# A change to a kernel

A Trainium2 kernel in Tile for eight cores. Each change is traced through the code before it is run; then its result is given, and at the end why.

## The kernel

This version passes the check below.

~~~python
from contextlib import ExitStack
import concourse.bass as bass
import concourse.tile as tile
from concourse import mybir
from concourse.replica_groups import PhysicalAddress, logical_to_physical_core_id
from concourse.kernels.custom_comms.operand import get_peer_info
from concourse.dve_ops import TENSOR_TENSOR_REDUCE_ADD_MAX, TENSOR_TENSOR_REDUCE_MULT_MAX
BF = mybir.dt.bfloat16
F16 = mybir.dt.float16
F32 = mybir.dt.float32
U8 = mybir.dt.uint8
ALU = mybir.AluOpType
ACT = mybir.ActivationFunctionType
AX = mybir.AxisListType
ALL = [list(range(8))]
MAGIC = 1536.0
def input_shard_spec():
    q4 = ("core_b", "hbm")
    all8 = ("core_a", "core_b", "hbm")
    return {
        "x": ("core_a", None, None),
        "ctx_4096": ("core_a", None, None),
        "L0_attn_conv_w": (q4, None),
        "L0_attn_conv_b": (q4,),
        "L0_attn_Wx": (None, q4),
        "L0_attn_Wdt": (q4, None),
        "L0_attn_dt_bias": (q4,),
        "L0_attn_A": (q4, None),
        "L0_attn_D_param": (q4,),
        "L0_attn_W_out": (all8, None),
        "L0_ffn_w_gate": (all8, None),
        "L0_ffn_w_up": (all8, None),
        "L0_ffn_w_down": (all8, None),
    }
def peers(arm):
    rank = arm.logical % 8
    chip = [PhysicalAddress.from_phys(logical_to_physical_core_id(arm.logical - rank + r, arm.node_id_4), node_id=arm.node_id_4)
            for r in range(8)]
    return rank, chip, lambda a, b: get_peer_info(chip[a], chip[b]).peer_dma_mask
def to_rank0(tc, cc, sem, dst, src):
    for arm in tc.SwitchCoreId([mybir.EngineType.Pool], n=128):
        rank, chip, mask = peers(arm)
        cc.remote_dma(dst[:, rank], src, remote_sem=sem, pid=chip[0].pnc, routing_id=chip[0].rid, dma_engine_mask=mask(rank, 0))
        if rank == 0:
            cc.wait_inc(sem, sum(bin(mask(r, 0)).count("1") for r in range(8)), acquire=[dst])
def to_batch(tc, cc, sem, dst, src):
    for arm in tc.SwitchCoreId([mybir.EngineType.Pool], n=128):
        rank, chip, mask = peers(arm)
        others = [rank ^ i for i in (3, 2, 1)]
        for i, to in enumerate(others):
            cc.remote_dma(dst[:, i], src, remote_sem=sem, pid=chip[to].pnc, routing_id=chip[to].rid, dma_engine_mask=mask(rank, to))
        cc.wait_inc(sem, sum(bin(mask(r, rank)).count("1") for r in others), acquire=[dst])
def swap_in_batch(tc, cc, sem, dst, src):
    for arm in tc.SwitchCoreId([mybir.EngineType.Pool], n=128):
        rank, chip, mask = peers(arm)
        others = [rank ^ i for i in (3, 2, 1)]
        for to in others:
            cc.remote_dma(dst[:, rank], src[:, to], remote_sem=sem, pid=chip[to].pnc, routing_id=chip[to].rid, dma_engine_mask=mask(rank, to))
        cc.wait_inc(sem, sum(bin(mask(r, rank)).count("1") for r in others), acquire=[dst])
def kernel(tc: tile.TileContext, ins: dict, outs: list) -> None:
    nc = tc.nc
    V, S, G, T = nc.vector, nc.scalar, nc.gpsimd, nc.tensor
    out = outs[0]
    pid = nc.partition_id()
    q = pid % 4
    b4 = (pid // 4) * 4
    es = ExitStack()
    P = es.enter_context(tc.sbuf_pool(name="P", bufs=1))
    X_es, O_es, SC_es, PRE_es = ExitStack(), ExitStack(), ExitStack(), ExitStack()
    XP = X_es.enter_context(tc.sbuf_pool(name="XP", bufs=1, side="right"))
    DR = es.enter_context(tc.tile_pool(name="DR", bufs=1, space=bass.MemoryType.DRAM))
    psY = es.enter_context(tc.psum_pool(name="psY", bufs=2))
    psT = es.enter_context(tc.psum_pool(name="psT", bufs=2))
    PSA_es, PSB_es = ExitStack(), ExitStack()
    psa = [PSA_es.enter_context(tc.psum_pool(name="psA", bufs=4))]
    def bank(shape=(128, 512), dt=F32):
        return psa[0].tile(list(shape), dt, name="bank")
    def ybank():
        return psY.tile([128, 512], F32, name="ybank")
    def tbank(dt=BF):
        return psT.tile([128, 1024], dt, name="tbank")
    def bcast(stream, dst, src, pattern="R p f -> S p R f", kind="repeat"):
        with tc.collective(replica_groups=ALL, shared_outs=[dst], sems=1, stream=stream) as cc:
            inc = cc.remote_dma_broadcast_einops(dst, src, remote_sem=cc.sems[0], **{kind: pattern})
            cc.wait_inc(cc.sems[0], inc, acquire=[dst])
    ident = P.tile([128, 128], BF, name="ident")
    ident16 = P.tile([128, 128], F16, name="ident16")
    ones = P.tile([128, 128], BF, name="ones")
    mhalf = P.tile([128, 8], F32, name="mhalf")
    nmagic = P.tile([128, 1], F32, name="nmagic")
    pmagic = P.tile([128, 1], F32, name="pmagic")
    qs_b = P.tile([128, 4], BF, name="qs_b")
    qs = P.tile([128, 4], F32, name="qs")
    qinv = P.tile([128, 4], F32, name="qinv")
    nzp = P.tile([128, 2], F32, name="nzp")
    s12 = P.tile([128, 1], F32, name="s12")
    s11 = P.tile([128, 1], F32, name="s11")
    A_sb = P.tile([128, 4, 16], F32, name="A_sb")
    vecs = P.tile([128, 12], F32, name="vecs")
    diagD = P.tile([128, 4, 128], BF, name="diagD")
    wdtT = P.tile([64, 4, 128], BF, name="wdtT")
    dtT = P.tile([64, 512], BF, name="dtT")
    bcn = P.tile([128, 4, 32], BF, name="bcn")
    CT = P.tile([16, 512], BF, name="CT")
    u = P.tile([128, 4, 512], BF, name="u")
    gate = P.tile([128, 4, 512], BF, name="gate")
    xo = P.tile([128, 1024], BF, name="xo")
    yrecv = [P.tile([128, 8, 128], BF, name=f"yrecv{c}") for c in range(4)]
    ys = [P.tile([128, 2, 512], BF, name=f"ys{i}") for i in range(2)]
    snds = {}
    def new_snd(tag):
        snds[tag] = P.tile([128, 2816], BF, name="snd_" + tag, tag="snd", bufs=2)
    ctxq = XP.tile([128, 8, 1024], BF, name="ctxq")
    V.memset(ones[:], 1.0)
    V.memset(mhalf[:], -0.5)
    for y in ys:
        V.memset(y[:], 0.0)
    V.memset(nmagic[:], -MAGIC)
    V.memset(pmagic[:], MAGIC)
    G.affine_select(out=ident[:], in_=ones[:], compare_op=ALU.is_equal, fill=0.0, base=0,
                    pattern=[[-1, 128]], channel_multiplier=1)
    S.preload_act_table_set("silu_and_others")
    PE_E, ACT_E, DVE_E, POOL_E, SP_E = (mybir.EngineType.PE, mybir.EngineType.Activation, mybir.EngineType.DVE,
                                        mybir.EngineType.Pool, mybir.EngineType.SP)
    def keep_warm(n, ps=None):
        ps = bank()[:] if ps is None else ps
        for _ in range(n):
            m = T.matmul(ps.rearrange("p (a t) -> p a t", a=4), ones[:], ones[:].unsqueeze(1).to_broadcast([128, 4, 128]), start=True, stop=True)
        return m
    RW_es, P2_es = ExitStack(), ExitStack()
    RW = RW_es.enter_context(tc.sbuf_pool(name="RW", bufs=1, side="right"))
    raw_g = RW.tile([128, 3, 1024], BF, name="raw_g", tag="gd", bufs=1)
    raw_u = RW.tile([128, 3, 1024], BF, name="raw_u")
    R2 = P2_es.enter_context(tc.sbuf_pool(name="PRE2", bufs=1, side="right"))
    xT = R2.tile([128, 8, 512], BF, name="xT")
    wTg = R2.tile([128, 4, 8, 128], BF, name="wTg")
    raw_o = R2.tile([128, 2048], BF, name="raw_o")
    craw67 = [R2.tile([128, 1024], BF, name=f"craw{k}") for k in (6, 7)]
    R = PRE_es.enter_context(tc.sbuf_pool(name="PRE", bufs=1))
    x_sb = R.tile([128, 4, 1024], BF, name="x_sb")
    xns = [R.tile([128, 1024], BF, name=f"xn{i}") for i in range(4)]
    dconv = R.tile([128, 2, 4, 128], BF, name="dconv")
    up = [R.tile([128, 516], BF, name=f"up{c}") for c in range(4)]
    wi = [R.tile([128, 1024], BF, name=f"wi{c}") for c in range(8)]
    wT = [R.tile([128, 8, 128], BF, name=f"wT{c}") for c in range(4)]
    craw = [R.tile([128, 1024], BF, name=f"craw{k}") for k in range(6)] + craw67
    acc = [R.tile([128, 512], F32, name=f"acc{c}") for c in range(2)]
    ms_all = tc.manual_schedule(engines={PE_E, ACT_E, DVE_E, POOL_E, SP_E})
    ms_all.__enter__()
    x, W_in, ctx = ins["x"], ins["L0_attn_W_in"], ins["ctx_4096"]
    def load_x(j):
        nc.sync.dma_start(out=x_sb[:, j, :], in_=x[0, j * 128:(j + 1) * 128, :])
    def load_wi(c):
        row = (c // 4) * 2048 + (c % 4) * 128
        nc.sync.dma_start(out=wi[c][:], in_=W_in[bass.ds(q * 512 + row, 128), :])
    def load_ctx(k):
        nc.sync.dma_start(out=craw[k][:], in_=ctx[0, k * 128:(k + 1) * 128, :])
    def load_gu(raw, nm):
        nc.sync.dma_start(out=raw[:, 0:2, :], in_=ins[nm][0:256, :].rearrange("(i p) k -> p i k", p=128))
        nc.sync.dma_start(out=raw[0:88, 2, :], in_=ins[nm][256:344, :])
    cw_b = R.tile([128, 4, 4], BF, name="cw_b")
    vec_b = R.tile([12, 128], BF, name="vec_b")
    wx_b = R.tile([96, 512], BF, name="wx_b")
    wdt_b = R.tile([128, 4, 64], BF, name="wdt_b")
    A_b = R.tile([128, 4, 16], BF, name="A_b")
    bcw_b = R.tile([128, 32], BF, name="bcw_b")
    dtw_b = R.tile([64, 1], BF, name="dtw_b")
    for i in range(2):
        nc.sync.dma_start(out=x_sb[:, 0, i * 512:(i + 1) * 512], in_=x[0, 0:128, i * 512:(i + 1) * 512])
    for j in range(1, 3):
        load_x(j)
    load_wi(0)
    load_x(3)
    for c in range(1, 4):
        load_wi(c)
    nc.gpsimd.dma_start(out=cw_b[:], in_=ins["L0_attn_conv_w"].ap().rearrange("(c p) k -> p c k", p=128))
    nc.gpsimd.dma_start(out=vec_b[0:4, :], in_=ins["L0_attn_conv_b"].ap().rearrange("(c p) -> c p", p=128))
    nc.gpsimd.dma_start(out=vec_b[4:8, :], in_=ins["L0_attn_dt_bias"].ap().rearrange("(c p) -> c p", p=128))
    nc.gpsimd.dma_start(out=vec_b[8:12, :], in_=ins["L0_attn_D_param"].ap().rearrange("(c p) -> c p", p=128))
    for i, nm in enumerate(("x1_scale", "x1_zp", "x2_scale", "x2_zp")):
        nc.sync.dma_start(out=qs_b[:, i:i + 1], in_=ins["L0_xattn_" + nm][:].partition_broadcast(128))
    nc.sync.dma_start(out=wx_b[:], in_=ins["L0_attn_Wx"][:, :])
    load_ctx(0)
    load_gu(raw_g, "L0_ffn_w_gate")
    load_ctx(1)
    load_ctx(2)
    load_gu(raw_u, "L0_ffn_w_up")
    for c in range(4, 8):
        load_wi(c)
    load_ctx(3)
    load_ctx(4)
    nc.sync.dma_start(out=wdt_b[:], in_=ins["L0_attn_Wdt"].ap().rearrange("(c p) r -> p c r", p=128))
    nc.sync.dma_start(out=dtw_b[:], in_=ins["L0_attn_dt_ln_w"].ap().rearrange("(r o) -> r o", o=1))
    nc.sync.dma_start(out=bcw_b[:, 0:16], in_=ins["L0_attn_b_ln_w"][:].partition_broadcast(128))
    nc.sync.dma_start(out=bcw_b[:, 16:32], in_=ins["L0_attn_c_ln_w"][:].partition_broadcast(128))
    nc.sync.dma_start(out=A_b[:], in_=ins["L0_attn_A"].ap().rearrange("(c p) n -> p c n", p=128))
    load_ctx(5)
    def pow_rs(mv, pool, tag, s2=None):
        ve = pool.tile([128, 1], F32, name="ve" + tag)
        if s2 is None:
            V.tensor_scalar(ve[:], mv[:, 1:2], 1e-5, None, op0=ALU.add)
        else:
            V.tensor_scalar(ve[:], mv[:, 1:2], 1e-5, s2, op0=ALU.add, op1=ALU.mult)
        rs = pool.tile([128, 1], F32, name="rs" + tag)
        G.tensor_tensor(rs[:], ve[:], mhalf[:, 0:1], op=ALU.pow)
        return rs
    lst = [R.tile([128, 2, 6], F32, name=f"stx{j}") for j in range(4)]
    lmv = [R.tile([128, 2], F32, name=f"mvx{j}") for j in range(4)]
    lrs = [None] * 4
    a1 = R.tile([128, 4], F32, name="a1")
    def bn(j, i):
        V.bn_stats(lst[j][:, i, :], x_sb[:, j, i * 512:(i + 1) * 512])
    def fin(j):
        V.bn_aggr(lmv[j][:], lst[j][:])
        lrs[j] = pow_rs(lmv[j], R, f"x{j}")
    def norm_x(j):
        if j == 2:
            V.tensor_scalar(xns[j][:], x_sb[:, j, :], a1[:, 1:2], lrs[j][:], op0=ALU.add, op1=ALU.mult)
        else:
            V.tensor_scalar(xns[j][:], x_sb[:, j, :], lmv[j][:, 0:1], lrs[j][:], op0=ALU.subtract, op1=ALU.mult)
    def t_x(j, eng):
        pt = psY.tile([128, 1024], BF, name="ybank")
        for k in range(8):
            T.transpose(pt[:, k * 128:(k + 1) * 128], xns[j][:, k * 128:(k + 1) * 128], ident[:])
        return lambda: eng(xT[:, :, j * 128:(j + 1) * 128], pt[:].rearrange("p (k t) -> p k t", k=8))
    def t_wi(c, eng):
        pt = tbank()
        for k in range(8):
            T.transpose(pt[:, k * 128:(k + 1) * 128], wi[c][:, k * 128:(k + 1) * 128], ident[:])
        dst = wT[c][:] if c < 4 else wTg[:, c - 4, :, :]
        return lambda: eng(dst.rearrange("p k t -> p (k t)"), pt[:])
    pin = {}
    def inproj(c, hf):
        if hf == 0:
            pin[c] = bank()
        for k in range(8):
            T.matmul(pin[c][:, hf * 256:(hf + 1) * 256], wT[c][:, k, :], xT[:, k, hf * 256:(hf + 1) * 256],
                     start=(k == 0), stop=(k == 7))
    def evac_up(c, a=0, b=512):
        S.copy(up[c][:, 4 + a:4 + b], pin[c][:, a:b])
    def conv_s(c, a):
        S.activation(acc[c][:, a:a + 256], up[c][:, 1 + a:257 + a], ACT.Copy, scale=cw[:, c, 0:1])
    def conv_v(c, a, k):
        o = acc[c][:, a:a + 256]
        V.scalar_tensor_tensor(o, up[c][:, 1 + k + a:257 + k + a], cw[:, c, k:k + 1], o, op0=ALU.mult, op1=ALU.add)
    def absmax(am, i, p, w):
        V.tensor_reduce(am[0:w, i:i + 1], p, axis=AX.X, op=ALU.max, apply_absolute_value=True)
    def scale_fin(am, n, w, tag):
        if n > 1:
            V.tensor_reduce(am[0:w, n:n + 1], am[0:w, 0:n], axis=AX.X, op=ALU.max)
        a = am[0:w, n:n + 1] if n > 1 else am[0:w, 0:1]
        sw = RW.tile([128, 1], F32, name="sw" + tag)
        V.tensor_scalar(sw[0:w, :], a, 1.0 / 127.0, 1e-8, op0=ALU.mult, op1=ALU.max)
        iw = RW.tile([128, 1], F32, name="iw" + tag)
        V.reciprocal(iw[0:w, :], sw[0:w, :])
        return sw, iw
    GU = ((0, 128), (128, 128), (256, 88))
    DCH = ((0, 1024), (1024, 2048), (2048, 2752))
    am_g = [RW.tile([128, 1], F32, name=f"amg{i}") for i in range(3)]
    am_d = RW.tile([128, 8], F32, name="amd")
    scales = {}
    def absmax_gu(raw, am, i):
        absmax(am[i], 0, raw[0:GU[i][1], i, :], GU[i][1])
    t16 = {}
    am_at = (0, 4, 2)
    am_h = RW.tile([128, 6], F32, name="amh")
    G.memset(am_h[:], 0.0)
    def amu_half(i):
        V.tensor_reduce(am_h[:, i:i + 1], raw_u[:, i // 2, i % 2 * 512:i % 2 * 512 + 512], axis=AX.X, op=ALU.max,
                        apply_absolute_value=True)
    def amu2_half(i):
        V.tensor_reduce(am_h[0:88, 2 + i:3 + i], raw_u[0:88, 2, i * 512:i * 512 + 512], axis=AX.X, op=ALU.max,
                        apply_absolute_value=True)
    def amu1_half(i):
        V.tensor_reduce(am_h[:, 4 + i:5 + i], raw_u[:, 1, i * 512:i * 512 + 512], axis=AX.X, op=ALU.max,
                        apply_absolute_value=True)
    for c in range(4):
        V.memset(up[c][:, 0:4], 0.0)
    keep_warm(12)
    S.activation(xns[2][:], x_sb[:, 2, :], ACT.Copy, accum_out=a1[:, 0:1])
    bn(0, 0)
    bn(0, 1)
    fin(0)
    bn(1, 0)
    bn(1, 1)
    G.tensor_scalar(a1[:, 1:2], a1[:, 0:1], -1.0 / 1024, 0.0, op0=ALU.mult, op1=ALU.add)
    fin(1)
    norm_x(0)
    cw = R.tile([128, 2, 4], F32, name="cw")
    V.tensor_copy(cw[:], cw_b[:, 0:2, :])
    S.activation(xns[2][:], x_sb[:, 2, :], ACT.Square, bias=a1[:, 1:2], accum_out=a1[:, 2:3])
    norm_x(1)
    V.tensor_scalar(a1[:, 3:4], a1[:, 2:3], 1.0 / 1024, 1e-5, op0=ALU.mult, op1=ALU.add)
    lrs[2] = R.tile([128, 1], F32, name="rsx2")
    G.tensor_tensor(lrs[2][:], a1[:, 3:4], mhalf[:, 0:1], op=ALU.pow)
    t_wi(0, S.copy)()
    keep_warm(1)
    t_x(0, V.tensor_copy)()
    t_x(1, V.tensor_copy)()
    t_wi(1, S.copy)()
    t_wi(2, S.copy)()
    norm_x(2)
    bn(3, 0)
    bn(3, 1)
    fin(3)
    G.affine_select(out=dconv[:], in_=cw_b[:, 2:4, :].unsqueeze(3).to_broadcast([128, 2, 4, 128]),
                    compare_op=ALU.is_equal, fill=0.0, base=0, pattern=[[0, 2], [0, 4], [-1, 128]], channel_multiplier=1)
    inproj(0, 0)
    evac_up(0, 0, 256)
    conv_s(0, 0)
    ex2 = t_x(2, S.copy)
    V.tensor_copy(qs[:], qs_b[:])
    V.reciprocal(qinv[:], qs[:])
    ex2()
    norm_x(3)
    V.tensor_scalar(nzp[:, 0:1], qs[:, 1:2], -1.0, None, op0=ALU.mult)
    V.tensor_scalar(nzp[:, 1:2], qs[:, 3:4], -1.0, None, op0=ALU.mult)
    t_wi(3, S.copy)()
    inproj(1, 0)
    evac_up(1, 0, 256)
    conv_s(1, 0)
    wxT = R.tile([128, 4, 96], BF, name="wxT")
    pt = tbank()
    T.transpose(pt[:, 0:12], vec_b[:], ident[0:12, 0:12])
    for c in range(4):
        T.transpose(pt[:, 128 + c * 96:128 + (c + 1) * 96], wx_b[:, c * 128:(c + 1) * 128], ident[0:96, 0:96])
    S.copy(wxT[:].rearrange("p c t -> p (c t)"), pt[:, 128:512])
    def silu_u(c, a, b, src):
        S.activation(u[:, c, a:b], src[:, a:b], ACT.Silu, bias=vecs[:, c:c + 1])
    inproj(2, 0)
    conv_v(0, 0, 1)
    absmax_gu(raw_g, am_g, 0)
    V.tensor_copy(vecs[:], pt[:, 0:12])
    conv_v(0, 0, 2)
    t_x(3, S.copy)()
    conv_v(0, 0, 3)
    for k in (1, 2, 3):
        conv_v(1, 0, k)
    inproj(3, 0)
    inproj(0, 1)
    silu_u(0, 0, 256, acc[0][:])
    evac_up(0, 256, 512)
    conv_s(0, 256)
    inproj(1, 1)
    evac_up(1, 256, 512)
    conv_s(1, 256)
    silu_u(1, 0, 256, acc[1][:])
    V.tensor_mul(s12[:], qs[:, 0:1], qs[:, 2:3])
    V.tensor_mul(s11[:], qs[:, 0:1], qs[:, 0:1])
    is12 = P.tile([128, 1], F32, name="is12")
    V.reciprocal(is12[:], s12[:])
    def ctx_quant(k, both=True):
        q8 = R.tile([128, 1024], U8, name="q8c", bufs=2)
        G.tensor_scalar(q8[:], craw[k][:], qinv[:, 2:3], qs[:, 3:4], op0=ALU.mult, op1=ALU.add)
        def finish():
            G.tensor_scalar(ctxq[:, k, :], q8[:], 1.0, nzp[:, 1:2], op0=ALU.mult, op1=ALU.add)
        if both:
            finish()
        return finish
    def conv_pe(c):
        pc = ybank()
        for k in range(4):
            T.matmul(pc[:], dconv[:, c - 2, k, :], up[c][:, 1 + k:513 + k], start=(k == 0), stop=(k == 3))
        return pc
    def quant_g(i, stage):
        r0, w = GU[i]
        if stage == 0:
            scales["g", i] = scale_fin(am_g[i], 1, w, f"g{i}")
            return
        sw, iw = scales["g", i]
        if stage == 1:
            t16[i] = R.tile([128, 1024], F16, name="t16", bufs=2)
            V.tensor_scalar(t16[i][0:w, :], raw_g[0:w, i, :], iw[0:w, :], MAGIC, op0=ALU.mult, op1=ALU.add)
        else:
            V.tensor_scalar(raw_g[0:w, i, :], t16[i][0:w, :], MAGIC, sw[0:w, :], op0=ALU.subtract, op1=ALU.mult)
    absmax_gu(raw_g, am_g, 1)
    for c, k in ((0, 1), (0, 2), (0, 3), (1, 1), (1, 2), (1, 3)):
        conv_v(c, 256, k)
    ctx_quant(0)
    G.affine_select(out=diagD[:], in_=vecs[:, 8:12].unsqueeze(2).to_broadcast([128, 4, 128]),
                    compare_op=ALU.is_equal, fill=0.0, base=0, pattern=[[0, 4], [-1, 128]], channel_multiplier=1)
    for k in range(1, 4):
        ctx_quant(k)
    inproj(2, 1)
    evac_up(2)
    inproj(3, 1)
    evac_up(3)
    pc2 = conv_pe(2)
    pc3 = conv_pe(3)
    silu_u(0, 256, 512, acc[0][:])
    silu_u(2, 0, 512, pc2[:])
    silu_u(1, 256, 512, acc[1][:])
    silu_u(3, 0, 512, pc3[:])
    for i in range(2):
        amu_half(i)
    absmax_gu(raw_g, am_g, 2)
    pw = bank()
    def pw_mm(i, c):
        for j in range(4):
            T.matmul(pw[:, j * 96:(j + 1) * 96], u[:, c, j * 128:(j + 1) * 128], wxT[:, c, :],
                     start=(i == 0 and j == 0), stop=(i == 3 and j == 3))
    pw_mm(0, 0)
    eg = t_wi(4, S.copy)
    pw_mm(1, 2)
    pw_mm(2, 1)
    pw_mm(3, 3)
    eg()
    part = R.tile([128, 384], BF, name="part")
    V.tensor_copy(part[:], pw[:, 0:384])
    recv = R.tile([128, 3, 384], BF, name="recv")
    with tc.collective(replica_groups=ALL, shared_outs=[recv[:]], sems=1, stream="ssm") as cc:
        to_batch(tc, cc, cc.sems[0], recv[:], part[:])
    ctx_quant(4)
    finish_5 = ctx_quant(5, False)
    def gate_mm(c, ps, k0=0, k1=8):
        for k in range(k0, k1):
            T.matmul(ps[:], wTg[:, c, k, :], xT[:, k, :], start=(k == 0), stop=(k == 7))
    def gate_silu(c, ps):
        return S.activation(gate[:, c, :], ps[:], ACT.Silu)
    pg0 = bank()
    e5 = t_wi(5, S.copy)
    e5()
    e6 = t_wi(6, S.copy)
    gate_mm(0, pg0, 0, 4)
    e6()
    t_wi(7, S.copy)()
    py = [ybank(), None, None, None]
    T.matmul(py[0][:], diagD[:, 0, :], u[:, 0, :], start=True, stop=False)
    quant_g(0, 0)
    quant_g(1, 0)
    for i in range(2):
        quant_g(i, 1)
    nmsw = R.tile([128, 2], F32, name="nmsw")
    V.tensor_scalar(nmsw[:, 0:1], scales["g", 0][0][:], -MAGIC, None, op0=ALU.mult)
    quant_g(1, 2)
    amu1_half(0)
    amu1_half(1)
    amu2_half(0)
    amu = RW.tile([128, 9], F32, name="amu")
    def u_scales(i):
        if i == 0:
            V.tensor_reduce(amu[:, 0:3], am_h[:].rearrange("p (i k) -> p i k", k=2), axis=AX.X, op=ALU.max)
        elif i == 1:
            V.tensor_scalar(amu[:, 3:6], amu[:, 0:3], 1.0 / 127.0, 1e-8, op0=ALU.mult, op1=ALU.max)
        else:
            V.reciprocal(amu[:, 6:9], amu[:, 3:6])
            for b in range(3):
                k = am_at[b] // 2
                scales["u", b] = (amu[:, 3 + k:4 + k], amu[:, 6 + k:7 + k])
    def dequant_g(i):
        S.activation(raw_g[:, i, :], t16[i][:], ACT.Identity, bias=nmsw[:, i:i + 1], scale=scales["g", i][0][:])
    bcw = R2.tile([128, 32], F32, name="bcw")
    dtw = R.tile([64, 1], F32, name="dtw")
    V.tensor_copy(dtw[:], dtw_b[:])
    pss = bank()
    for r in range(4):
        T.matmul(pss[:, 0:384], ident[:], recv[:, r - 1, :] if r else part[:],
                 start=(r == 0), stop=(r == 3))
    pt = tbank()
    for c in range(4):
        T.transpose(pt[0:64, c * 128:(c + 1) * 128], wdt_b[:, c, :], ident[:])
    gate_mm(0, pg0, 4, 8)
    keep_warm(6)
    pss3 = pss[:, 0:384].rearrange("p (j f) -> p j f", j=4)
    sq = R2.tile([128, 4, 96], F32, name="sq")
    S.activation(sq[:].rearrange("p j f -> p (j f)"), pss[:, 0:384], ACT.Square)
    dequant_g(0)
    gate_silu(0, pg0)
    ms = R2.tile([128, 12], F32, name="ms")
    V.tensor_reduce(ms[:, 0:4], sq[:, :, 0:64], axis=AX.X, op=ALU.add)
    V.tensor_scalar(ms[:, 0:4], ms[:, 0:4], 1.0 / 64, 1e-6, op0=ALU.mult, op1=ALU.add)
    rss = R2.tile([128, 12], F32, name="rss")
    G.tensor_tensor(rss[:, 0:4], ms[:, 0:4], mhalf[:, 0:4], op=ALU.pow)
    V.tensor_reduce(ms[:, 4:12].rearrange("p (j h) -> p j h", j=4),
                    sq[:, :, 64:96].rearrange("p j (h n) -> p j h n", h=2), axis=AX.X, op=ALU.add)
    V.tensor_scalar(ms[:, 4:12], ms[:, 4:12], 1.0 / 16, 1e-6, op0=ALU.mult, op1=ALU.add)
    G.tensor_tensor(rss[:, 4:12], ms[:, 4:12], mhalf[:], op=ALU.pow)
    finish_5()
    V.tensor_scalar(wdtT[:].rearrange("p c t -> p (c t)"), pt[0:64, 0:512], dtw[:], None, op0=ALU.mult)
    quant_g(2, 0)
    V.tensor_copy(bcw[:], bcw_b[:])
    V.tensor_copy(ident16[:], ident[:])
    V.tensor_copy(A_sb[:], A_b[:])
    dtn = R2.tile([128, 4, 64], BF, name="dtn")
    V.tensor_tensor(dtn[:], pss3[:, :, 0:64], rss[:, 0:4].unsqueeze(2).to_broadcast([128, 4, 64]), op=ALU.mult)
    ptd = tbank()
    for j in range(4):
        T.transpose(ptd[0:64, j * 128:(j + 1) * 128], dtn[:, j, :], ident[:])
    keep_warm(2)
    quant_g(2, 1)
    V.tensor_copy(dtT[:], ptd[0:64, 0:512])
    quant_g(2, 2)
    PRE_es.close()
    WG = es.enter_context(tc.sbuf_pool(name="WG", bufs=1, reuse_waits="tile"))
    SC = SC_es.enter_context(tc.sbuf_pool(name="SC", bufs=1, reuse_waits="tile"))
    dB = SC.tile([128, 4, 16, 128], BF, name="dB")
    dl = [SC.tile([128, 512], F32, name=f"dl{c}") for c in range(4)]
    duT = [SC.tile([128, 4, 128], BF, name=f"duT{c}") for c in range(4)]
    Cb = SC.tile([128, 16, 512], BF, name="Cb")
    wg = WG.tile([128, 8, 8 * 344], BF, name="wg")
    def delta_mm(c, ps):
        T.matmul(ps[:], wdtT[:, c, :], dtT[:], start=True, stop=True)
        return ps
    def softplus(c, ps, a=0, b=512):
        S.activation(dl[c][:, a:b], ps[:, a:b], ACT.Softplus, bias=vecs[:, 4 + c:5 + c])
    def make_du(c, eng):
        du = u[:, 0, :]
        eng.tensor_tensor(du, dl[c][:], u[:, c, :], op=ALU.mult)
        return du
    def trans_du(c, du):
        pt = tbank()
        for j in range(4):
            T.transpose(pt[:, j * 128:(j + 1) * 128], du[:, j * 128:(j + 1) * 128], ident[:])
        return duT[c][:].rearrange("p j d -> p (j d)"), pt[:, 0:512]
    S.preload_act_table_set("softplus")
    dp0 = delta_mm(0, psT.tile([128, 512], F32, name="tbank"))
    for a in (0, 256):
        softplus(0, dp0, a, a + 256)
    S.preload_act_table_set("exp_and_others")
    sc = R2.tile([128, 4, 2, 16], F32, name="sc")
    V.tensor_tensor(sc[:], rss[:, 4:12].rearrange("p (j h) -> p j h", j=4).unsqueeze(3).to_broadcast([128, 4, 2, 16]),
                    bcw[:].rearrange("p (h n) -> p h n", h=2).unsqueeze(1).to_broadcast([128, 4, 2, 16]), op=ALU.mult)
    V.tensor_tensor(bcn[:], pss3[:, :, 64:96], sc[:].rearrange("p j h n -> p j (h n)"), op=ALU.mult)
    ptc = tbank()
    for j in range(4):
        T.transpose(ptc[0:16, j * 128:(j + 1) * 128], bcn[:, j, 16:32], ident[:])
    def make_dB(n):
        G.affine_select(out=dB[:, :, n, :], in_=bcn[:, :, n:n + 1].to_broadcast([128, 4, 128]),
                        compare_op=ALU.is_equal, fill=0.0, base=0, pattern=[[0, 4], [-1, 128]], channel_multiplier=1)
    def dve_dB(n):
        V.tensor_tensor(dB[:, :, n, :], ident[:].unsqueeze(1).to_broadcast([128, 4, 128]),
                        bcn[:, :, n:n + 1].to_broadcast([128, 4, 128]), op=ALU.mult)
    dAs = [SC.tile([128, 2, 512], F32, name=f"dA{i}") for i in range(3)]
    for dA in dAs:
        G.memset(dA[:, :, 0:1], 0.0)
    for n in range(0, 11):
        make_dB(n)
    du0 = gate[:, 3, :]
    ptu = [tbank(), bank((128, 1024), BF)]
    for i, p in enumerate(ptu):
        k = 0
        V.tensor_tensor(du0[:, i * 256:(i + 1) * 256], dl[0][:, i * 256:(i + 1) * 256], u[:, 0, i * 256:(i + 1) * 256], op=ALU.mult)
        for j in (2 * i, 2 * i + 1):
            T.transpose(p[:, k + j % 2 * 128:k + (j % 2 + 1) * 128], du0[:, j * 128:(j + 1) * 128], ident[:])
    keep_warm(2, ybank()[:])
    V.tensor_copy(CT[:], ptc[0:16, 0:512])
    for i, p in enumerate(ptu):
        V.tensor_copy(duT[0][:, 2 * i:2 * i + 2, :].rearrange("p j d -> p (j d)"), p[:, 0:256])
    amu2_half(1)
    cdram = DR.tile([16, 512], BF, name="cdram")
    nc.sync.dma_start(out=cdram[:], in_=CT[:])
    for n0, n1 in ((0, 2), (2, 4), (4, 8), (8, 12), (12, 16)):
        nc.sync.dma_start(out=Cb[:, n0:n1, :], in_=cdram[n0:n1, :].partition_broadcast(128))
    nc.sync.dma_start(out=raw_o[:], in_=ins["L0_attn_W_out"][:, :])
    load_ctx(6)
    load_ctx(7)
    nc.sync.dma_start(out=xo[:], in_=x[0, bass.ds(q * 128, 128), :])
    ms_all.__exit__(None, None, None)
    hs = {}
    def exp_dA(c, n, dA, k):
        S.activation(dA[:, k, 1:512], dl[c][:, 1:512], ACT.Exp, scale=A_sb[:, c, n:n + 1])
    def step(c, n):
        apart = (c, n) == (0, 0)
        pbs, dA = [], [dAs[(c * 16 + n) // 2 % 3]] * 2
        if apart:
            dA[1] = dAs[2]
        h = SC.tile([128, 2, 512], BF, name=f"h{c}_{n}", tag="h", bufs=4)
        for k in range(2):
            if k == 0 or apart:
                pb = psB.tile([128, 2, 512], F32, name="pb")
                if (c, n) not in ((0, 0), (3, 12), (3, 14)):
                    for a in range(2):
                        T.matmul(pb[:, a, 0:256].rearrange("p (a t) -> p a t", a=2), ident[:], ones[:].unsqueeze(1).to_broadcast([128, 2, 128]), start=True, stop=True)
            pbs.append(pb)
            for j in range(4):
                T.matmul(pb[:, k, j * 128:(j + 1) * 128], duT[c][:, j, :], dB[:, j, n + k, :], start=True, stop=True)
            exp_dA(c, n + k, dA[k], k)
            hs[c, n + k] = h, k
        if n == 0 and c:
            py[c] = ybank()
            T.matmul(py[c][:], diagD[:, c, :], u[:, c, :], start=True, stop=False)
        return pbs, dA, h
    def scan(pbs, dA, h, k=None):
        f = lambda t: t[:].rearrange("p a t -> p (a t)") if k is None else t[:, k, :]
        V.tensor_tensor_scan(f(h), f(dA[k or 0]), f(pbs[k or 0]), 0.0, op0=ALU.mult, op1=ALU.add)
    def times_c(c, n, eng, two=False):
        h, k = hs[c, n]
        h = h[:] if two else h[:, k, :]
        eng.tensor_tensor(h, h, Cb[:, n:n + 2, :] if two else Cb[:, n, :], op=ALU.mult)
    def add_y(c, n):
        h, k = hs[c, n]
        T.matmul(py[c][:], ident[:], h[:, k, :], start=False, stop=(n == 15))
    def finish_c(c):
        y = ys[c % 2]
        yv = y[:, bass.ds(pid // 4, 1), :].rearrange("p a t -> p (a t)")
        if c in (1, 2):
            half = duT[0][:].rearrange("p j d -> p (j d)")
            S.activation(half, py[c][:], ACT.Copy, scale=0.5)
            last_y = V.tensor_tensor(yv, half, gate[:, c, :], op=ALU.mult)
        elif c:
            last_y = V.scalar_tensor_tensor(yv, py[c][:], 0.5, gate[:, c, :], op0=ALU.mult, op1=ALU.mult)
        else:
            last_y = V.tensor_tensor(yv, py[c][:], gate[:, c, :], op=ALU.mult)
        return last_y
    def send_y(c):
        if c == 3:
            with tc.collective(replica_groups=ALL, shared_outs=[yrecv[3][:]], sems=1, stream="y") as cc:
                swap_in_batch(tc, cc, cc.sems[0], yrecv[3][:], ys[1][:].rearrange("p a (s t) -> p (a s) t", s=4))
            return
        bcast("y", yrecv[c][:], ys[c % 2][:].rearrange("p a (s t) -> p (a s) t", s=4), "R p S f -> S p R f", "rearrange")
    gps = {}
    def gate_part(c, k0):
        if k0 == 0:
            gps[c] = ybank()
        gate_mm(c, gps[c], k0, k0 + 2)
    th = [R2.tile([128, 512], BF, name=f"th{i}") for i in range(2)]
    def gate_tanh(c):
        S.activation(th[c % 2][:], gps[c][:], ACT.Tanh, scale=0.5)
    def gate_fin(c):
        V.scalar_tensor_tensor(gate[:, c, :], th[c % 2][:], 1.0, gps[c][:], op0=ALU.add, op1=ALU.mult)
    dps = {}
    def deltas():
        for c in (1, 2):
            dps[c] = delta_mm(c, psT.tile([128, 512], F32, name="tbank"))
    def visit():
        S.preload_act_table_set("softplus")
        softplus(1, dps[1])
        dps[3] = delta_mm(3, psT.tile([128, 512], F32, name="tbank"))
        softplus(2, dps[2])
        softplus(3, dps[3])
        S.preload_act_table_set("exp_and_others")
    q8w = RW.tile([128, 1024], mybir.dt.int8, name="q8w")
    raw_d = []
    def quant1(raw, w, kk, key):
        S.activation(q8w[0:w, 0:kk], raw, ACT.Copy, scale=scales[key][1][0:w, :])
    def quant2(raw, w, kk, key):
        S.activation(raw, q8w[0:w, 0:kk], ACT.Copy, scale=scales[key][0][0:w, :])
    def trans_gu(raw, tag, i):
        if i == 0:
            new_snd(tag)
        r0, w = GU[i]
        pt = tbank()
        for k in range(8):
            T.transpose(pt[:, k * 128:k * 128 + w], raw[0:w, i, k * 128:(k + 1) * 128], ident[0:w, 0:w])
        sv = snds[tag][:, 0:2752].rearrange("p (k o) -> p k o", k=8)
        return lambda: S.copy(sv[:, :, r0:r0 + w], pt[:].rearrange("p (k o) -> p k o", k=8)[:, :, 0:w])
    def trans_o(k0):
        if k0 == 0:
            new_snd("o")
        pt = tbank()
        for k in range(8):
            T.transpose(pt[:, k * 128:(k + 1) * 128], raw_o[:, (k0 + k) * 128:(k0 + k + 1) * 128], ident[:])
        return lambda: S.copy(snds["o"][:, k0 * 128:(k0 + 8) * 128], pt[:])
    q8r = R2.tile([128, 1024], U8, name="q8r")
    def ctx_a(k):
        S.activation(q8r[:], craw[k][:], ACT.Identity, bias=qs[:, 3:4], scale=qinv[:, 2:3])
    def ctx_b(k):
        S.activation(ctxq[:, k, :], q8r[:], ACT.Identity, bias=nzp[:, 1:2])
    def load_d():
        raw_d.append(RW.tile([128, 3072], BF, name="raw_d", tag="gd", bufs=1))
        nc.sync.dma_start(out=raw_d[0][:, 0:2752], in_=ins["L0_ffn_w_down"][:, :])
    def trans_d(k0):
        if k0 == 0:
            new_snd("d")
            G.memset(snds["d"][64:128, 21 * 128:22 * 128], 0.0)
        sd = snds["d"]
        pt = tbank()
        nk = min(8, 22 - k0)
        for k in range(nk):
            w = min(128, 2752 - (k0 + k) * 128)
            T.transpose(pt[0:w, k * 128:(k + 1) * 128], raw_d[0][:, (k0 + k) * 128:(k0 + k) * 128 + w], ident[:])
        if k0 + nk == 22:
            def evac():
                S.copy(sd[:, k0 * 128:21 * 128], pt[:, 0:(nk - 1) * 128])
                S.copy(sd[0:64, 21 * 128:22 * 128], pt[0:64, (nk - 1) * 128:nk * 128])
            return evac
        else:
            S.copy(sd[:, k0 * 128:(k0 + nk) * 128], pt[:, 0:nk * 128])
    holder = {}
    def open_out():
        P2_es.close()
        O = O_es.enter_context(tc.sbuf_pool(name="O", bufs=1, side="right", reuse_waits="tile"))
        holder["wout"] = O.tile([128, 8, 16, 128], BF, name="wout")
    def send_wout():
        wout_f = holder["wout"][:].rearrange("p r k o -> p r (k o)")
        if True:
            bcast("wo", wout_f, snds["o"][:, 0:2048])
    def send_wg():
        if True:
            bcast("wg", wg[:], snds["g"][:, 0:2752])
    po = []
    PO = ((0, 512), (512, 768), (768, 1024))
    def open_po():
        i = len(po)
        po.append((psY if i == 2 else psT).tile([128, 512], F32, name="ybank" if i == 2 else "tbank"))
        a, b = PO[i]
        T.matmul(po[i][:, 0:b - a], ident[:], xo[:, a:b], start=True, stop=False)
    def out_proj(c, i):
        a, b = PO[i]
        for s in range(4):
            T.matmul(po[i][:, 0:b - a].rearrange("p (r o) -> p r o", o=128),
                     yrecv[c][:, bass.ds(b4 + s, 1), :].rearrange("p a t -> p (a t)"),
                     holder["wout"][:, a // 128:b // 128, s * 4 + c, :], start=False, stop=(c == 3 and s == 3))
    AMD = ((0, 480), (480, 1456), (1456, 2432), (2432, 2752))
    def amd(i):
        absmax(am_d, i, raw_d[0][:, AMD[i][0]:AMD[i][1]], 128)
    def out_proj3(j, pieces=(0, 1, 2)):
        s = (pid + j) % 4
        if j:
            y = yrecv[3][:, bass.ds(b4 + s, 1), :]
        else:
            y = ys[1][:].rearrange("p a (s t) -> p (a s) t", s=4)[:, bass.ds(pid, 1), :]
        for i in pieces:
            a, b = PO[i]
            T.matmul(po[i][:, 0:b - a].rearrange("p (r o) -> p r o", o=128), y.rearrange("p a t -> p (a t)"),
                     holder["wout"][:, a // 128:b // 128, bass.ds(s * 4 + 3, 1), :].rearrange("p r a o -> p r (a o)"), start=False, stop=(j == 3))
    dus = {}
    def du_a(c):
        dus[c] = make_du(c, G)
    def du_b(c):
        S.copy(*tds[c])
    tds = {}
    def du_t(c):
        tds[c] = trans_du(c, dus[c])
    later = {}
    def put(key, f):
        later[key] = f()
    def run(key):
        later.pop(key)()
    acts = {}
    def at(c, n, f, *a):
        acts.setdefault((c, n), []).append(lambda: f(*a))
    def quant_u(i, f):
        w = GU[i][1]
        f(raw_u[0:w, i, :], w, 1024, ("u", i))
    for i in range(3):
        at(0, 8 + 2 * i, u_scales, i)
    at(0, 6, deltas)
    at(0, 8, visit)
    at(0, 9, du_a, 1)
    at(0, 13, du_t, 1)
    at(0, 15, du_b, 1)
    for g, k in ((1, 1), (2, 10), (3, 25)):
        for i in range(4):
            at(*divmod(k + ((0, 0, 2, 4)[i] if g == 1 else min(i, 2)), 16), gate_part, g, 2 * i)
        at(*divmod(k + (5 if g == 1 else 3), 16), gate_tanh, g)
        at(*divmod(k + (6 if g == 1 else 4), 16), gate_fin, g)
    for i in range(3):
        k = (10, 14, 16)[i]
        at(*divmod(k, 16), put, f"g{i}", lambda i=i: trans_gu(raw_g, "g", i))
        at(*divmod(k + 2, 16), run, f"g{i}")
    at(1, 4, send_wg)
    at(1, 3, du_a, 2)
    at(1, 9, du_t, 2)
    at(1, 14, du_b, 2)
    for i in range(2):
        at(1, 3 + 2 * i, put, f"o{i}", lambda i=i: trans_o(8 * i))
        at(1, 5 + 2 * i, run, f"o{i}")
    at(1, 6, ctx_a, 6)
    at(1, 9, ctx_b, 6)
    at(1, 11, ctx_a, 7)
    at(1, 13, ctx_b, 7)
    at(2, 1, du_a, 3)
    at(2, 7, du_t, 3)
    at(2, 13, du_b, 3)
    at(2, 2, open_out)
    at(2, 4, send_wout)
    for i in range(3):
        k = 34 + 5 * i
        at(*divmod(k, 16), quant_u, i, quant1)
        at(*divmod(k + 2, 16), quant_u, i, quant2)
        at(*divmod(k + 5, 16), put, f"u{i}", lambda i=i: trans_gu(raw_u, "u", i))
        at(*divmod(k + 8, 16), run, f"u{i}")
    for n in (4, 5, 11):
        at(3, n, open_po)
    at(1, 10, load_d)
    for c, ns in enumerate(((7, 9, 11), (8, 11, 12), (13, 14, 15))):
        for i in range(3):
            at(3, ns[i], out_proj, c, i)
    for n in range(11, 16):
        at(0, n - 6, make_dB, n)
    on_dve = {(0, 5), (3, 13), (3, 15)}
    LAG = 6
    PSA_es.close()
    psB = PSB_es.enter_context(tc.psum_pool(name="psB", bufs=2))
    waiting = []
    def dve_c():
        while waiting:
            times_c(*waiting.pop(0), V)
    with tc.manual_schedule(engines={PE_E, ACT_E, DVE_E, POOL_E}):
        for i in range(0, 64, 2):
            c, n = divmod(i, 16)
            t = step(c, n)
            for k in range(2):
                for f in acts.get((c, n + k), ()):
                    f()
            singles = i in (0, 62)
            pool_c = [k for k in range(2) if (c, n + k) not in on_dve]
            if singles:
                for k in range(2):
                    scan(*t, k)
                    if k in pool_c:
                        times_c(c, n + k, G)
                    dve_c()
                    if k not in pool_c:
                        waiting.append((c, n + k))
            else:
                scan(*t)
                if len(pool_c) == 2:
                    times_c(c, n, G, two=True)
                else:
                    for k in pool_c:
                        times_c(c, n + k, G)
                dve_c()
                waiting += [(c, n + k) for k in range(2) if k not in pool_c]
            for k in range(2):
                if i + k >= LAG:
                    add_y(*divmod(i + k - LAG, 16))
            if 0 < c < 4 and n == (0, 4, 8, 6)[c]:
                finish_c(c - 1)
            if 0 < c < 4 and n == (0, 14, 14, 6)[c]:
                send_y(c - 1)
        dve_c()
        pw = psB.tile([128, 2, 512], F32, name="pb")
        for i in range(64, 64 + LAG):
            add_y(*divmod(i - LAG, 16))
            if i < 66:
                keep_warm(1, pw[:, 0, :])
        amd(0)
        last_y = finish_c(3)
        send_y(3)
        out_proj3(0)
        keep_warm(2, pw[:, 0, :])
        S.preload_act_table_set("silu_and_others")
    PSB_es.close()
    psa[0] = es.enter_context(tc.psum_pool(name="psA2", bufs=4))
    SC_es.close()
    ms_post = tc.manual_schedule(engines={PE_E, ACT_E, DVE_E, POOL_E})
    ms_post.__enter__()
    with tc.issue_after(last_y.ins):
        for i in (1, 2):
            amd(i)
    for i in range(3):
        for j in range(1, 4):
            out_proj3(j, (i,))
    keep_warm(10)
    WU = es.enter_context(tc.sbuf_pool(name="WU", bufs=1, reuse_waits="tile"))
    wu = WU.tile([128, 8, 2752], BF, name="wu", offset=0)
    bcast("wu", wu[:], snds["u"][:, 0:2752])
    Q = es.enter_context(tc.sbuf_pool(name="Q", bufs=1, reuse_waits="tile"))
    x1 = Q.tile([128, 1024], F32, name="x1")
    st = Q.tile([128, 3, 6], F32, name="st2")
    for i, p in enumerate((po[0][:], po[1][:, 0:256], po[2][:, 0:256])):
        V.bn_stats(st[:, i, :], p)
    mv = Q.tile([128, 2], F32, name="mv2")
    V.bn_aggr(mv[:], st[:])
    rs = pow_rs(mv, Q, "2", s11[:])
    nb2 = Q.tile([128, 2], F32, name="nb2")
    V.tensor_scalar(nb2[:, 1:2], mv[:, 0:1], -1.0, None, op0=ALU.mult)
    amd(3)
    V.tensor_reduce(am_d[:, 4:5], am_d[:, 0:4], axis=AX.X, op=ALU.max)
    V.tensor_scalar(nb2[:, 0:1], nb2[:, 1:2], rs[:], qs[:, 1:2], op0=ALU.mult, op1=ALU.add)
    xq8 = Q.tile([128, 1024], U8, name="xq8")
    xq = Q.tile([128, 1024], BF, name="xq", tag="xi")
    xqT = Q.tile([128, 1024], BF, name="xqT", tag="xT")
    def transposes(src, k0, n, dt, idt, pt):
        for k in range(n):
            T.transpose(pt[:, k * 128:(k + 1) * 128], src[:, (k0 + k) * 128:(k0 + k + 1) * 128], idt[:])
        return pt[:, 0:n * 128]
    def transpose_xq(a, b):
        return transposes(xq, a // 128, (b - a) // 128, BF, ident, bank((128, 1024), BF))
    def quant_xq8(eng, a, b):
        src = po[max(a // 256 - 1, 0)][:, a % 512 if a < 512 else 0:][:, 0:b - a]
        if eng is V:
            V.tensor_scalar(xq8[:, a:b], src, rs[:], nb2[:, 0:1], op0=ALU.mult, op1=ALU.add)
        else:
            S.activation(xq8[:, a:b], src, ACT.Identity, bias=nb2[:, 0:1], scale=rs[:])
    def quant_xq(eng, a, b):
        if eng is V:
            V.tensor_scalar(xq[:, a:b], xq8[:, a:b], qs[:, 1:2], None, op0=ALU.subtract)
        else:
            S.activation(xq[:, a:b], xq8[:, a:b], ACT.Identity, bias=nzp[:, 0:1])
    pts = {}
    qa, qb, qc, qd = (V, 0, 256), (V, 256, 512), (S, 512, 768), (S, 768, 1024)
    def trans_xq(eng, a, b):
        pts[a] = transpose_xq(a, b)
    def evac_xq(eng, a, b):
        (V.tensor_copy if eng is V else S.copy)(xqT[:, a:b], pts[a])
    quant_xq8(*qa)
    V.tensor_scalar(am_d[:, 5:6], am_d[:, 4:5], 1.0 / 127.0, 1e-8, op0=ALU.mult, op1=ALU.max)
    quant_xq8(*qc)
    quant_xq(*qa)
    V.reciprocal(am_d[:, 6:7], am_d[:, 5:6])
    scales["d"] = (am_d[:, 5:6], am_d[:, 6:7])
    quant_xq8(*qb)
    quant_xq8(*qd)
    trans_xq(*qa)
    evac_xq(*qa)
    quant_xq(*qc)
    quant_xq(*qb)
    quant_xq(*qd)
    trans_xq(*qc)
    evac_xq(*qc)
    q8d = Q.tile([128, 1024], mybir.dt.int8, name="q8d")
    for a, b in DCH:
        G.tensor_scalar(q8d[:, 0:b - a], raw_d[0][:, a:b], scales["d"][1], 0.0, op0=ALU.mult, op1=ALU.add)
        G.tensor_scalar(raw_d[0][:, a:b], q8d[:, 0:b - a], scales["d"][0], 0.0, op0=ALU.mult, op1=ALU.add)
    def evac_magic(eng, dst, src):
        if eng is V:
            V.tensor_scalar(dst, src, MAGIC, None, op0=ALU.subtract)
        else:
            S.activation(dst, src, ACT.Identity, bias=nmagic[:])
    xx = Q.tile([128, 1028], F32, name="x2")
    junk = Q.tile([128, 256], F32, name="junk")
    halves = (xx[:, 0:512], xx[:, 512:1024])
    mm = Q.tile([128, 16], F32, name="mm")
    st = Q.tile([128, 21], F32, name="st3")
    for i in range(3):
        V.memset(st[:, 3 * i:3 * i + 1], 256.0)
    parts = ((0, 256), (256, 512), (512, 768), (768, 896), (896, 1024))
    xh = [halves[a // 512][:, a % 512:a % 512 + b - a] for a, b in parts]
    def add_x1(i, ps):
        a, b = parts[i]
        V.custom_op(TENSOR_TENSOR_REDUCE_ADD_MAX, out=xh[i], in0=ps[:, 0:b - a], in1=x1[:, a:b], s0=-3.0e38, s1=s12[:],
                    accum_out=mm[:, 8 + i:9 + i])
    def min_x2(i):
        V.tensor_reduce(xx[:, 1024 + i:1025 + i], xh[i], axis=AX.X, op=ALU.min)
    def act_stats(i):
        S.activation(junk[:], xh[i], ACT.Identity, scale=1.0 / 256, accum_out=st[:, 3 * i + 1:3 * i + 2])
        S.activation(junk[:], xh[i], ACT.Square, scale=-1.0, bias=st[:, 3 * i + 1:3 * i + 2], accum_out=st[:, 3 * i + 2:3 * i + 3])
    pss = {}
    def x2_mm(i, ks):
        a, b = parts[i]
        if i not in pss:
            pss[i] = psY.tile([128, 512], F32, name="ybank") if i == 0 else bank()
        for k in ks:
            T.matmul(pss[i][:, 0:b - a], xqT[:, k * 128:(k + 1) * 128], ctxq[:, k, a:b], start=(k == 0), stop=(k == 7))
    x2_mm(0, (0, 1))
    trans_xq(*qd)
    trans_xq(*qb)
    evac_xq(*qd)
    evac_xq(*qb)
    for (u0, u1), p in zip(PO, po):
        S.activation(x1[:, u0:u1], p[:, 0:u1 - u0], ACT.Copy, scale=is12[:])
    x2_mm(1, (0, 1))
    for i in (0, 1):
        x2_mm(i, (4, 5, 2, 3, 6, 7))
    for i in range(5):
        if i > 1:
            x2_mm(i, range(8))
        ps = pss[i]
        if i == 4:
            min_x2(2)
        add_x1(i, ps)
        if i < 3:
            act_stats(i)
        if i < 2:
            min_x2(i)
    for i in (3, 4):
        V.bn_stats(st[:, 6 * i - 9:6 * i - 3], xh[i])
    for k0 in (0, 8):
        trans_d(k0)
    late_d = trans_d(16)
    keep_warm(2)
    mv = Q.tile([128, 2], F32, name="mv3")
    V.tensor_reduce(mm[:, 3:4], mm[:, 8:13], axis=AX.X, op=ALU.max)
    V.tensor_reduce(mm[:, 4:5], xx[:, 768:1027], axis=AX.X, op=ALU.min)
    V.bn_aggr(mv[:], st[:])
    ve = Q.tile([128, 1], F32, name="ve3")
    V.tensor_scalar(ve[:], mv[:, 1:2], 1e-5, 1e-16, op0=ALU.add, op1=ALU.mult)
    rs8 = Q.tile([128, 1], F32, name="rs3")
    G.tensor_tensor(rs8[:], ve[:], mhalf[:, 0:1], op=ALU.pow)
    V.tensor_tensor(mm[:, 5:6], mv[:, 0:1], mm[:, 3:4], op=ALU.subtract)
    c3 = Q.tile([128, 4], F32, name="c3")
    V.tensor_scalar(c3[:, 0:1], mv[:, 0:1], -1.0, None, op0=ALU.mult)
    V.tensor_scalar(mm[:, 5:6], mm[:, 5:6], -1e-30, None, op0=ALU.min)
    O_es.close()
    RW_es.close()
    X_es.close()
    O2 = es.enter_context(tc.sbuf_pool(name="O2", bufs=1, side="right", reuse_waits="tile"))
    wd = O2.tile([128, 8, 22 * 128], BF, name="wd")
    V.tensor_scalar(mm[:, 6:7], mm[:, 4:5], mv[:, 0:1], mm[:, 5:6], op0=ALU.subtract, op1=ALU.min)
    ix = Q.tile([128, 1], F32, name="ix3")
    V.reciprocal(ix[:], mm[:, 6:7])
    a3 = Q.tile([128, 2], F32, name="a3")
    V.scalar_tensor_tensor(a3[:, 0:1], ix[:], -127.0, rs8[:], op0=ALU.mult, op1=ALU.min)
    V.tensor_scalar(a3[:, 1:2], c3[:, 0:1], a3[:, 0:1], MAGIC, op0=ALU.mult, op1=ALU.add)
    x16 = Q.tile([128, 1024], F16, name="x16")
    xiT = Q.tile([128, 1024], BF, name="xiT", tag="xT")
    x3 = ((V, 0, 256, halves[0][:, 0:256]), (V, 256, 512, halves[0][:, 256:512]), (S, 512, 1024, halves[1]))
    for eng, a, b, src in x3:
        if eng is V:
            V.tensor_scalar(x16[:, a:b], src, a3[:, 0:1], a3[:, 1:2], op0=ALU.mult, op1=ALU.add)
        else:
            S.activation(x16[:, a:b], src, ACT.Identity, bias=a3[:, 1:2], scale=a3[:, 0:1])
    for eng, a, b in ((V, 0, 256), (V, 256, 512), (S, 512, 768), (V, 768, 1024)):
        pt = bank((128, 1024), F16)
        evac_magic(eng, xiT[:, a:b], transposes(x16, a // 128, (b - a) // 128, F16, ident16, pt))
    late_d()
    bcast("wd", wd[:], snds["d"][:])
    sx = Q.tile([128, 1], F32, name="sx3")
    V.tensor_tensor(mm[:, 7:8], mm[:, 6:7], rs8[:], op=ALU.mult)
    V.tensor_scalar(sx[:], mm[:, 7:8], -1e-8 / 127.0, 1e-8, op0=ALU.mult, op1=ALU.max)
    h = O2.tile([128, 2752], BF, name="hh")
    nsx = Q.tile([128, 1], F32, name="nsx")
    V.tensor_scalar(nsx[:], sx[:], -1.0, None, op0=ALU.mult)
    hm = Q.tile([128, 11], F32, name="hm")
    def ffn_gate(r, a, b):
        pg = bank()
        for k in range(8):
            T.matmul(pg[:, a:b], xiT[:, k * 128:(k + 1) * 128], wg[:, r, k * 344 + a:k * 344 + b], start=(k == 0), stop=(k == 7))
        sgm = Q.tile([128, 344], F32, name="sgm", bufs=2)
        S.activation(sgm[:, a:b], pg[:, a:b], ACT.Silu, scale=sx[:])
        return sgm
    sgms = [ffn_gate(r, 0, 344) for r in range(2)]
    for r, a, b in [(r, 0, 344) for r in range(7)] + [(7, 0, 232), (7, 232, 344)]:
        sgm = sgms[r] if r < 2 else ffn_gate(r, a, b)
        pu = bank()
        for k in range(8):
            T.matmul(pu[:, a:b], xiT[:, k * 128:(k + 1) * 128], wu[:, r, k * 344 + a:k * 344 + b], start=(k == 0), stop=(k == 7))
        hr = h[:, r * 344 + a:r * 344 + b]
        if r < 7:
            V.scalar_tensor_tensor(hr, pu[:, a:b], sx[:], sgm[:, a:b], op0=ALU.mult, op1=ALU.mult)
            V.tensor_reduce(hm[:, r:r + 1], hr, axis=AX.X, op=ALU.max, apply_absolute_value=True)
        else:
            for dst, sc, i in ((hr, sx, 7), (junk[:, 0:b - a], nsx, 8)):
                i += 2 if a else 0
                V.custom_op(TENSOR_TENSOR_REDUCE_MULT_MAX, out=dst, in0=pu[:, a:b], in1=sgm[:, a:b], s0=-3.0e38, s1=sc[:],
                            accum_out=hm[:, i:i + 1])
    keep_warm(6)
    hmj = Q.tile([128, 11], F32, name="hmj")
    sh = Q.tile([128, 1], F32, name="sx4")
    V.tensor_scalar(hmj[:], hm[:], 1.0 / 127.0, 1e-8, op0=ALU.mult, op1=ALU.max, accum_out=sh[:])
    ih = Q.tile([128, 1], F32, name="ix4")
    V.reciprocal(ih[:], sh[:])
    h16 = O2.tile([128, 2816], F16, name="h16")
    G.memset(h16[:, 2752:2816], MAGIC)
    hT = O2.tile([128, 22 * 128], BF, name="hT")
    o = Q.tile([128, 1024], BF, name="o", tag="xi")
    of = out.rearrange("b t d -> (b t) d").rearrange("(r p) d -> p r d", p=128)
    def quant_h(eng, a, b):
        if eng is V:
            V.tensor_scalar(h16[:, a:b], h[:, a:b], ih[:], MAGIC, op0=ALU.mult, op1=ALU.add)
        else:
            S.activation(h16[:, a:b], h[:, a:b], ACT.Identity, bias=pmagic[:], scale=ih[:])
    HG = ((0, 2), (2, 6), (6, 10), (10, 14), (14, 18), (18, 22))
    def trans_h(i):
        k0, k1 = HG[i]
        p = transposes(h16, k0, k1 - k0, F16, ident16, tbank(F16))
        evac_magic(S if i in (2, 4) else V, hT[:, k0 * 128:k1 * 128], p)
    def down(ps, c0, w, ks):
        r0, n = c0 // 128, w // 128
        for k in ks:
            T.matmul(ps[:, 0:w].rearrange("p (r o) -> p r o", r=n), hT[:, k * 128:(k + 1) * 128],
                     wd[:, r0:r0 + n, k * 128:(k + 1) * 128], start=(k == 0), stop=(k == 21))
    ps0 = bank()
    for eng, a, b in ((V, 0, 256), (S, 1024, 2048), (V, 256, 1024)):
        quant_h(eng, a, b)
    trans_h(0)
    trans_h(1)
    quant_h(V, 2048, 2752)
    for i in range(6):
        down(ps0, 0, 256, range(*HG[i]))
        if i + 2 < 6:
            trans_h(i + 2)
    ms_post.__exit__(None, None, None)
    og = [t.rearrange("p (r o) -> p r o", r=8) for t in (
        u[:].rearrange("p c t -> p (c t)"), gate[:].rearrange("p c t -> p (c t)"), snds["u"][:, 0:2048], snds["d"][:, 0:2048])]
    with tc.collective(replica_groups=ALL, shared_outs=og, sems=5, stream="out") as cc:
        for f, (c0, w) in enumerate(((0, 256), (256, 256), (512, 256), (768, 128), (896, 128))):
            ps = ps0 if f == 0 else bank()
            if f:
                down(ps, c0, w, range(22))
            if f == 4:
                done = bank()
                T.matmul(done[:, 0:16], hT[:, 0:128], wd[:, 0, 0:16], start=True, stop=True)
            cs = slice(c0, c0 + w)
            V.scalar_tensor_tensor(o[:, cs], ps[:, 0:w], sh[:], halves[c0 // 512][:, c0 % 512:c0 % 512 + w], op0=ALU.mult, op1=ALU.add)
            oc = og[c0 // 256][:, :, c0 % 256:c0 % 256 + w]
            to_rank0(tc, cc, cc.sems[f], oc, o[:, cs])
            if f < 2:
                nc.scalar.dma_start(out=of[:, :, c0:c0 + w], in_=og[f])
    with tc.manual_schedule(engines={ACT_E}):
        S.copy(mm[:, 0:1], done[:, 0:1])
        S.copy(mm[:, 1:2], mm[:, 0:1])
        nc.scalar.dma_start(out=of[:, :, 512:768], in_=og[2])
    nc.sync.dma_start(out=of[:, :, 768:1024], in_=og[3])
    es.close()
~~~

## The check

Each version is built for the chip and then run in the instruction-level simulator with its race detector on. The run must end, and the outputs must be finite and agree with the reference within bounds. A version can fail by a data race, a semaphore race, a deadlock, NaN or inf, wrong values, a read of memory that it has not written, or a refusal by the build. The simulator fills memory that was never written with NaN and refuses most reads of bytes that still belong to an earlier tile. Tile gives a tile its slot at its first write; tiles of one tag take their slots in the order in which the code first writes them, while other ready work may be reordered; a deadlock over slots is found when the kernel is built.

## Change 1, to the kernel above

~~~diff
--- before.py
+++ after.py
@@ -46,14 +46,14 @@
 def to_batch(tc, cc, sem, dst, src):
     for arm in tc.SwitchCoreId([mybir.EngineType.Pool], n=128):
         rank, chip, mask = peers(arm)
-        others = [rank ^ i for i in (3, 2, 1)]
+        others = [rank ^ i for i in ((2, 3, 1) if rank % 2 else (3, 2, 1))]
         for i, to in enumerate(others):
             cc.remote_dma(dst[:, i], src, remote_sem=sem, pid=chip[to].pnc, routing_id=chip[to].rid, dma_engine_mask=mask(rank, to))
         cc.wait_inc(sem, sum(bin(mask(r, rank)).count("1") for r in others), acquire=[dst])
 def swap_in_batch(tc, cc, sem, dst, src):
     for arm in tc.SwitchCoreId([mybir.EngineType.Pool], n=128):
         rank, chip, mask = peers(arm)
-        others = [rank ^ i for i in (3, 2, 1)]
+        others = [rank ^ i for i in ((2, 3, 1) if rank % 2 else (3, 2, 1))]
         for to in others:
             cc.remote_dma(dst[:, rank], src[:, to], remote_sem=sem, pid=chip[to].pnc, routing_id=chip[to].rid, dma_engine_mask=mask(rank, to))
         cc.wait_inc(sem, sum(bin(mask(r, rank)).count("1") for r in others), acquire=[dst])
~~~

### Trace

1. Hunk one alters `others` in `to_batch`: odd ranks use the XOR distances (2, 3, 1), even ranks keep (3, 2, 1). The only call passes `recv`, shape [128, 3, 384] bf16, `part`, and the one semaphore of stream "ssm". Hunk two makes the same alteration in `swap_in_batch`. Its only call passes `yrecv[3]`, [128, 8, 128] bf16, `ys[1]` and the semaphore of stream "y". No shape, tag, pool or PSUM bank changes.

2. Legality. `rank` is `arm.logical % 8`, a Python integer for each arm of `SwitchCoreId`, so the conditional is settled when the arm is built. XOR with 1, 2 or 3 stays within ranks 0–3 or 4–7. `i` is still 0..2, so `dst[:, i]` is within the three blocks.

3. Does the semaphore count still match? The wait is `sum(bin(mask(r, rank)).count("1") for r in others)`. For rank 0 the set is {3, 2, 1}. For rank 1 it is 1^2, 1^3, 1^1 = {3, 2, 0}, the same set as before. Each sender still sends once to each of its three peers. The sum ignores order, so the count is met exactly by the arrivals, and no hang follows from it.

4. `swap_in_batch`: does order decide an address? The line is `cc.remote_dma(dst[:, rank], src[:, to], ...)`. Destination block `rank` names the sender, and source block `to` names the receiver. Rank 1 now sends to 3, 2, 0, always into block 1 of each. Rank 0 receives from 3, 2, 1 into blocks 3, 2, 1, which are distinct. `out_proj3` reads `b4 + s` for s = (pid + j) % 4 with j = 1..3, exactly those peers, and takes its own block from `ys[1]`. This hunk changes only issue order, so it closes.

5. `to_batch`: does order decide an address here? The line is `cc.remote_dma(dst[:, i], src, ...)`, where `i` is the position in the sender's own list. For even senders, distance 3→block 0, 2→1, 1→2. For odd senders, distance 2→0, 3→1, 1→2.

6. Receiver 0, by hand. Sender 3 is odd, distance 3: block 1. Sender 2 is even, distance 2: block 1. Sender 1 is odd, distance 1: block 2. So ranks 3 and 2 both write rank 0's `recv[:, 1]`, 768 bytes per partition, and block 0 is written by nobody.

7. Receiver 1: sender 2 (even, distance 3) writes block 0; sender 3 (odd, distance 2) writes block 0; sender 0 (even, distance 1) writes block 2. Block 1 stays unwritten. Receiver 6: sender 5 (odd, distance 3) block 1, sender 4 (even, distance 2) block 1, sender 7 block 2. The same pattern holds on all eight cores, since distance 2 keeps parity and distance 3 flips it. Before the change, every distance had one block on all senders, so the three writes were disjoint.

8. Does anything order the two writes to one block? They are issued by the Pool engines of two different cores. Within `to_batch` each core only sends and then does a single `cc.wait_inc` on arrivals at itself; no sender waits for another sender's landing in a third core. The Trainium skill's DMA page states that nothing orders DMAs across the engines and that the completion semaphore is the ordering an author has. The receiver's wait orders both writes before its reads, not one write before the other. The pair is unordered on every schedule.

9. What the reader meets later: `T.matmul(pss[:, 0:384], ident[:], recv[:, r - 1, :] if r else part[:], ...)` with r = 1..3 reads all three blocks. Block 0 on even ranks and block 1 on odd ranks were never filled; the only writer of `recv` in the code is this collective. That read would meet never-written bytes, filled with NaN in the simulator. Even with other contents there, one peer's partial sum is lost.

10. Weighing. Two faults share one cause: a double write of one block of `recv` by two cores, and a block left empty. The double write comes first, because it happens before the wait passes and before the matmul reads. The unwritten read is the next candidate if the detector does not pair writes from two remote cores. The forecast is a data race on `recv`.

Verdict before the run: it fails with a data race (chance of passing: 2 in 100).

### Result

The version failed with a data race.

~~~text
concourse.bass_interp.WorkerRaceCondition: Worker process crashed during simulation: 3 (exit code 1), 4 (exit code 1), 5 (exit code 1), 6 (exit code 1)
Worker 3 raised bass_rust.RaceCondition: Multi-core race on recv_565: prior op issued by core 0, current op issued by core 1 (detected on core 2)
WRITE(recv_565) without proper synchronization with prior op WRITE(recv_565) that updates collective_0_88 to 16, but this WRITE only waited on collective_0_88 >= 0.
Prior Instruction I-587 :  PL RemoteDMAHostgenTriggerAnt out=[dt.bfloat16@recv_565_set+384:[[1152, 128], [1, 384]]] in=[dt.bfloat16@part_563_set:[[384, 128], [1, 384]]] local_sem_update=SyncUpdate(sync_type='semaphore', id=131, ant_name='DMAHOSTGEN2_88', update_mode='sem-add-imm', update_value=16, update_reg=None) dma_engine_masks=[65535] alu_ops=[0] n_srcs=[1] n_dsts=[1] dst_core_ids=[6] dst_routing_ids=[0] dst_write_sems=[101] dst_write_sem_names=['collective_0_88'] src_core_ids=[256] src_read_sems=[256] src_read_sem_names=['']  layer=timed_kernel
Current Instruction I-591 :  PL RemoteDMAHostgenTriggerAnt out=[dt.bfloat16@recv_565_set+384:[[1152, 128], [1, 384]]] in=[dt.bfloat16@part_563_set:[[384, 128], [1, 384]]] local_sem_update=SyncUpdate(sync_type='semaphore', id=131, ant_name='DMAHOSTGEN2_88', update_mode='sem-add-imm', update_value=16, update_reg=None) dma_engine_masks=[65535] alu_ops=[0] n_srcs=[1] n_dsts=[1] dst_core_ids=[6] dst_routing_ids=[0] dst_write_sems=[101] dst_write_sem_names=['collective_0_88'] src_core_ids=[256] src_read_sems=[256] src_read_sem_names=['']  layer=timed_kernel
Prior Instruction Traceback:
File "kernel.py", line 412, in kernel
to_batch(tc, cc, cc.sems[0], recv[:], part[:])
File "kernel.py", line 51, in to_batch
cc.remote_dma(dst[:, i], src, remote_sem=sem, pid=chip[to].pnc, routing_id=chip[to].rid, dma_engine_mask=mask(rank, to))
~~~

## Trying a fix

Step 8 found it, with step 5's mapping: on core 2, cores 0 (distance 2) and 1 (distance 3) both write offset 384 of `recv_565`, block 1, unordered. The block must follow the distance, not list position; `3 - (rank ^ to)` restores that and keeps the new orders.

~~~diff
--- before.py
+++ after.py
@@ -48,6 +48,6 @@
         rank, chip, mask = peers(arm)
         others = [rank ^ i for i in ((2, 3, 1) if rank % 2 else (3, 2, 1))]
-        for i, to in enumerate(others):
-            cc.remote_dma(dst[:, i], src, remote_sem=sem, pid=chip[to].pnc, routing_id=chip[to].rid, dma_engine_mask=mask(rank, to))
+        for to in others:
+            cc.remote_dma(dst[:, 3 - (rank ^ to)], src, remote_sem=sem, pid=chip[to].pnc, routing_id=chip[to].rid, dma_engine_mask=mask(rank, to))
         cc.wait_inc(sem, sum(bin(mask(r, rank)).count("1") for r in others), acquire=[dst])
 def swap_in_batch(tc, cc, sem, dst, src):
~~~

Distances 3, 2, 1 map to blocks 0, 1, 2 on every sender, so each receiver gets three disjoint writes and all of `recv` is filled. The counts in `wait_inc` ignore order and stay met. `swap_in_batch` already addresses by rank. The sums in `pss` keep their order too. What remains is a fault tied to the differing send orders in the arms, hidden so far; nothing printed points to one. Chance of passing: 95 in 100.

The patched version passed the check.

The run confirms that with `3 - (rank ^ to)` as the block the collective builds, ends and gives right values with both new send orders in place; the patched version was not run on a chip. The patch cures the fault, adds no order and gives up no part of the change. The `swap_in_batch` hunk ran only together with it, so no run tested it alone; it needs no mending, since its blocks are named by rank.

## Why change 1 failed

The rule: where several senders write one remote buffer with nothing to order their writes, the destination block must be a function of sender and receiver that differs for every sender to one receiver. A position in the sender's own list is such a function when all ranks use one list of distances; when the lists differ, two senders to one receiver can have it at the same position. The kernel before the change used (3, 2, 1) everywhere, and that protected `dst[:, i]`. Here `cc.wait_inc` holds back the receiver's later accesses of `dst`, not the senders' writes, so it puts neither sender's write before the other's.

On a chip this does harm too (not run): one peer's partial sum is overwritten, and the matmul over `recv[:, r - 1, :]` reads a block nobody filled (0 on even ranks, 1 on odd).

The trace in hindsight. The forecast of the trace was right. Step 6 decided it: it ran one receiver by hand and found two senders of different parity on one block; step 8 showed that nothing orders them.

Recounted, the receivers 0, 1 and 6, the sets of step 3 and the 768 bytes all hold.

The result settles the doubt in step 10 whether the detector pairs writes from two remote cores: it does. The unwritten block of step 9 does not appear in the printed message; the patched version does not have it, since distances 3, 2 and 1 fill blocks 0, 1 and 2.

To carry over. When a change reorders a list of peers per rank, check whether the list position also picks the remote destination slot, and list the slots of all senders to one receiver, including senders that use different lists (here, those of each parity).
